# Cross-attention, self-attention and a gated mixture-of-experts block with layer norms

A Trainium2 kernel in raw Bass, and a series of changes to it. Each change is traced through the code, then its result is given.

The kernel first runs cross-attention over 16 chunks of 512 query columns, then self-attention over head pairs, then gated experts. In each chunk PE writes 32 score tiles into a ring of PSUM banks, the Scalar engine applies Exp into the eight slots of `PT`, and PE adds the weighted values into `ACC`; the semaphores `exp_filled`, `exp_free` and `pv_done` order this ring. Row maxima for coming chunks are computed in `pairS` by PE and the Vector engine, split into two parts by Pool, and placed in rows 32 and 33 of `qparts` either by `place_rows` on the sync queue or by PE and `max_move`. The prologue list `PRO` and the tables `LATER` and `BETWEEN` fix one common order of turns, `EXP_TURN` and `MAX_TURN`, which every engine uses for its counts. The sync queue also copies query and key parts into place, collects the finished sums, and loads the weights of the later stages.

## The inputs

The reference program's inputs, by name, type and shape:

~~~text
x: float32 [2, 256, 256]
ctx_1024: float32 [2, 4096, 256]
L0_xattn_w_q: float32 [256, 256]
L0_xattn_w_kv: float32 [256, 32]
L0_xattn_w_concat: float32 [256, 256]
L0_attn_W_qkv: float32 [256, 3072]
L0_attn_b_qkv: float32 [3072]
L0_attn_W_out: float32 [1024, 256]
L0_attn_b_out: float32 [256]
L0_ffn_gate_w: float32 [16, 256]
L0_ffn_gate_bias: float32 [16]
L0_ffn_Wg: float32 [16, 128, 256]
L0_ffn_Wu: float32 [16, 128, 256]
L0_ffn_Wd: float32 [16, 256, 128]
L0_ffn_Ws_g: float32 [256, 256]
L0_ffn_Ws_u: float32 [256, 256]
L0_ffn_Ws_d: float32 [256, 256]
~~~

## The kernel

This version passes the check below. Parts that the changes do not touch are left out, as marked.

~~~python
from contextlib import ExitStack
import numpy as np
import concourse.bass as bass
from concourse import mybir
ALU = mybir.AluOpType
ACT = mybir.ActivationFunctionType
AX = mybir.AxisListType.X
F32 = mybir.dt.float32
BF16 = mybir.dt.bfloat16
I32 = mybir.dt.int32
F32R = mybir.dt.float32r
P = 128
B, L, D = 2, 256, 256
S = 4096
T = B * L // P
KD = D // P
XH, XD = 16, 16
KT = S // P
CW = 512
NCH = XH * L // CW
NBLK = CW // P
QUADS = KT // 4
VW = 32
AH, AD = 16, 64
DIM = AH * AD
NPAIR = AH // 2
AQ = KD * 2 * P
VG = 512
NCYC = NPAIR * B
E, I = 16, 128
NE = 2 + E
EU = KD * 2 * P
NG, TG, TOPK = 4, 2, 4
RU, RD, RG, RH = 6, 4, 3, 3
SPLIT_UP = {3: 0, 5: 1, 7: 2, 9: 3, 11: 4, 12: 5}
SPLIT_DOWN = {5: 0, 7: 1, 9: 2}
AHEAD_D = len(SPLIT_DOWN)
EPS = 1e-5
RSQRT_MAGIC = float(0x5F3759DF)
BIG = 3.0e38
FOR_EXP, FOR_MAX = slice(0, 64), slice(64, 128)
LEAD = NBLK + 1
NPAIR_K = S // 1024
def q_place(c, i):
    c %= NCH
    return (i, XD * c) if c >= 4 else (c // 2, XD * (2 * (c % 2) + i))
def o_place(c, i):
    c %= NCH
    return (i, XD * c) if c < 6 else (c - 6, XD * (6 + i))
def sums_copies(g):
    return sum(2 if c < 6 else 4 for c in range(g % NCH + 1))
def q_copies(c):
    return sum(6 if i % NCH >= 4 else 12 for i in range(c, 0, -2))
BY_DMA = range(2, 15)
def max_parts(c):
    return (range(0, NBLK - 1), range(NBLK - 1, NBLK)) if c in BY_DMA else (range(0, NBLK),)
def parts_to(c, part):
    return sum(len(max_parts(i)) for i in range(c)) + part + 1
PRO = [("xT", 0), ("kv", 0, 0), ("qT", 0, 0), ("ks", 0, 0), ("ks", 0, 1), ("qs", 0), ("max", 0, 0, 0), ("max", 0, 1, 0),
       ("ks", 0, 2), ("ks", 0, 3), ("max", 0, 2, 0), ("max", 0, 3, 0), ("max", 0, 0, 1), ("kv", 0, 1), ("max", 0, 1, 1),
       ("max", 0, 2, 1), ("ks", 0, 4), ("ks", 0, 5), ("max", 0, 3, 1), ("max", 0, 0, 2), ("ks", 0, 6), ("ks", 0, 7),
       ("max", 0, 1, 2), ("max", 0, 2, 2), ("v", 0, 0), ("max", 0, 3, 2), ("qT", 1, 0), ("max", 0, 0, 3),
       ("v", 0, 1), ("max", 0, 1, 3), ("max", 0, 2, 3), ("xT", 1), ("max", 0, 3, 3), ("kv", 1, 0),
       ("max", 1, 0, 0), ("qT", 0, 1), ("max", 1, 0, 1), ("rows", 0), ("max", 1, 0, 2), ("qT", 1, 1), ("max", 1, 0, 3)]
LATER = {(0, 11): ("v", 1, 0), (1, 11): ("kv", 1, 1), (2, 11): ("v", 1, 1)}
NCHUNK = B * NCH
K_ROWS = (0, 48, 64, 112), (16, 80)
Q_ROWS = (0, 16, 64, 80), (48, 112)
def placed():
    at = {where: [what] for where, what in LATER.items()}
    for g in range(1, NCHUNK):
        if g not in BY_DMA:
            at.setdefault((g - 1, 30), []).append(("rows", g))
    return at
BETWEEN = placed()
AT_ONCE, APART = {3: (0, 1)}, {1: (0,), 3: (1,)}
SIDES_AT = [APART, AT_ONCE, APART, APART, APART, APART, APART, APART]
AHEAD_OF = [(c, blk, kp) for c in range(1, NCHUNK) for blk in range(NBLK) for kp in range(NPAIR_K)][NPAIR_K:]
def pair_at(g, s):
    n = (g * KT + s) // 2
    return AHEAD_OF[n] if n < len(AHEAD_OF) else None
def turns():
    exp_turn, max_turn = {}, {}
    for what in PRO:
        ring = max_turn if what[0] == "max" else exp_turn
        ring[what] = len(ring)
    for g in range(NCHUNK):
        for s in range(KT):
            for what in BETWEEN.get((g, s), ()):
                exp_turn[what] = len(exp_turn)
            exp_turn["s", g, s] = len(exp_turn)
            if s % 2 == 0 and pair_at(g, s):
                max_turn[("max", *pair_at(g, s))] = len(max_turn)
    return exp_turn, max_turn
EXP_TURN, MAX_TURN = turns()
LAST_RING = 5
WITH_NEXT = [s for s in range(3, KT - 1, LAST_RING) if s % 8 != 7]
CLOSE_AT, MEAN_AT, PARTS_AT = 0, 7, 20
BY_BATCH = 3
CYCLES = ([(p, b) for p in range(NPAIR - BY_BATCH) for b in range(B)]
          + [(p, b) for b in range(B) for p in range(NPAIR - BY_BATCH, NPAIR)])
CYCLE_OF = {pb: n for n, pb in enumerate(CYCLES)}
LAST_OF = [max(n for n, (p, b) in enumerate(CYCLES) if b == batch) for batch in range(B)]
def fills():
    at = {1: [("q", 1), ("v", 0, 2), ("k", 1), ("v", 0, 3)]}
    for n in range(2, NCYC - 6):
        at[n] = [("k" if n % 2 else "q", n // 2 + 1)]
    for p in range(NPAIR - 2, NPAIR):
        at[NCYC - 6 + p - (NPAIR - 2)] = [("q", p), ("k", p)]
    at[2].append(("v", 1, 2))
    at[4].append(("v", 1, 3))
    return at
FILLS = fills()
LAST_FILL = max(FILLS)
PJ_ORDER = [what for n in sorted(FILLS) for what in FILLS[n]]
PJ_TURN = {what: n for n, what in enumerate(PJ_ORDER)}
V_ORDER = [("v", 0, 0), ("v", 0, 1), ("v", 1, 0), ("v", 1, 1)] + [what for what in PJ_ORDER if what[0] == "v"]
AT_TURN = {n: what for what, n in EXP_TURN.items()}
HALVED = [what for what in EXP_TURN if what[0] in ("qT", "kv")]
class Chain:
    def __init__(self, eng, sem):
        self.eng, self.sem, self.n, self.extra = eng, sem, 0, 0
    def loop(self, turn, per):
        self.start, self.per, self.extra = self.n, per, turn * per
    def end(self, turns):
        assert self.n - self.start == self.per, (self.n - self.start, self.per)
        self.n += self.per * (turns - 1)
        self.extra = 0
    def step(self, ins):
        self.n += 1
        ins.then_inc(self.sem, 1)
        self.eng.wait_ge(self.sem, self.extra + self.n)
def build(nc, x, ctxT, w_q, w_kv, w_cat, w_qk, w_v, b_qkv, w_out, b_out, gate_wT, gate_b, w_up, w_down, out):
    with ExitStack() as stack:
        def sb(name, shape, dt=F32):
            return stack.enter_context(nc.sbuf_tensor(name, shape, dt))
        def sem(name):
            return stack.enter_context(nc.semaphore(name))
        bank = [stack.enter_context(nc.psum_tensor(f"bank{i}", [P, 512], F32)) for i in range(4)]
        pairS = [stack.enter_context(nc.psum_tensor(f"pairS{i}", [P, 1024], F32)) for i in range(2)]
        ACC = bank[2]
        MISC = bank[3]
        EXP = [bank[0], bank[1], MISC]
        LAST = [EXP[(EXP_TURN["s", NCHUNK - 1, 0] + i) % 3] for i in range(3)] + [
            pairS[0][:, i * 512:(i + 1) * 512] for i in range(2)]
        XB = [bank[0], bank[1]]
        OFF = pairS[1]
# ... lines 148 to 172 left out
        PT = Pb[:].rearrange("p a (c k) -> p (a c) k", k=512)
# ... lines 174 to 177 left out
        with ExitStack() as cross:
            def xb(name, shape, dt=F32):
                return cross.enter_context(nc.sbuf_tensor(name, shape, dt))
# ... lines 181 to 190 left out
            O = xb("O", [P, 2, P])
# ... lines 192 to 194 left out
            V = [xb(f"V{b}", [P, KT, VW]) for b in range(B)]
# ... lines 196 to 215 left out
        def pT_bank(u):
            return after_fills[u % 2 if u // 2 > LAST_FILL else 0]
# ... lines 218 to 258 left out
        def _(sp):
            sp.dma_start(xs[:, 0:2, :], x_dram[:, 0:2, :]).then_inc(x_in, 16)
            sp.dma_start(wkv[:], w_kv.rearrange("(k p) n -> p k n", p=P)).then_inc(wkv_in, 16)
            sp.dma_start(wq[:], w_q.rearrange("(k p) n -> p k n", p=P)).then_inc(wq_in, 16)
            def load_ctx(b, s):
                sp.dma_start(ctx[s][:], ctxT[b].rearrange("(k p) s -> p k s", p=P)[
                    :, :, s * S // 2:(s + 1) * S // 2]).then_inc(ctx_in[b][s], 16)
# ... lines 266 to 268 left out
            def place_plain():
                for dst, rows, at in ((kparts[1], slice(32, 48), 0), (qparts, slice(0, 16), CW)):
                    n = dst.shape[1] - at
                    src = accS[0][rows, :].bitcast(F32).unsqueeze(1).broadcast_to([16, n // 512, 512])
                    for r in (32, 96):
                        sp.dma_start(dst[r:r + 16, at:].bitcast(F32).rearrange("p (a n) -> p a n", n=512), src
                                     ).then_inc(plain_in, 16)
            def place_q(c):
                if c >= 3:
                    sp.wait_ge(qs_in[c % 2], 16 * q_copies(c - 2))
                at, b = c * CW, c // NCH
                for part, rows in zip((qh, ql), Q_ROWS):
                    for to in rows:
                        dst = qparts[to:to + XD, at:at + CW].bitcast(F32).rearrange("p (i n) -> p i n", i=2)
                        if c % NCH >= 4:
                            r = q_place(c, 0)[1]
                            sp.dma_start(dst, part[r:r + XD, :, b * L:(b + 1) * L].bitcast(F32)
                                         ).then_inc(qs_in[c % 2], 16)
                        else:
                            for i in range(2):
                                m, r = q_place(c, i)
                                sp.dma_start(dst[:, i, :], part[r:r + XD, m, b * L:(b + 1) * L].bitcast(F32)
                                             ).then_inc(qs_in[c % 2], 16)
            def place_k(s, tiles):
                sp.wait_ge(exp_free, EXP_TURN["kv", 1, s] + 1)
                sp.wait_ge(low_done, HALVED.index(("kv", 1, s)) + 1)
                for j in tiles:
                    at = (4 * s + j) * 512
                    for part, rows in zip((kvh, kvl), K_ROWS):
                        for to in rows:
                            sp.dma_start(kparts[1][to:to + XD, at:at + 512].bitcast(F32),
                                         part[32 * j:32 * j + XD, s, :].bitcast(F32)
                                         ).then_inc(ks_in[s], 16)
            def gather(g):
                sp.wait_ge(acc_saved, g + 1)
                if g:
                    b, c = (g - 1) // NCH, (g - 1) % NCH
                    sp.wait_ge(sums_in[b], 16 * sums_copies(g - 1))
                for j in range(1, 4):
                    sp.dma_start(quarters[:, j - 1, :], accS[g % 2][32 * j:32 * j + 32, :]).then_inc(quarters_in, 16)
            def place_sums(g):
                b = g // NCH
                cols = slice(b * L, (b + 1) * L)
                sp.wait_ge(quarters_added, g + 1)
                for dst, rows in ((numer, slice(0, XD)), (denom, slice(XD, 2 * XD))):
                    src = quarters[rows, 0, :].rearrange("p (i n) -> p i n", i=2)
                    if g % NCH < 6:
                        r = o_place(g, 0)[1]
                        sp.dma_start(dst[r:r + XD, :, cols], src).then_inc(sums_in[b], 16)
                    else:
                        for i in range(2):
                            k, r = o_place(g, i)
                            sp.dma_start(dst[r:r + XD, k, cols], src[:, i, :]).then_inc(sums_in[b], 16)
            def place_rows(c):
                for part, blocks in enumerate(max_parts(c)):
                    sp.wait_ge(mparts_ready, parts_to(c, part))
                    for blk in blocks:
                        at = c * CW + blk * P
                        for n in range(2):
                            sp.dma_start(qparts[32 + n:33 + n, at:at + P].bitcast(F32),
                                         mcols[c % 2][:, n, blk:blk + 1].bitcast(F32)).then_inc(rows_in[c % 2], 16)
            def q_parts(m, b):
                sp.wait_ge(exp_free, EXP_TURN["qT", m, b] + 1)
                sp.wait_ge(low_done, HALVED.index(("qT", m, b)) + 1)
            sp.wait_ge(plain_done, 1)
            place_plain()
            q_parts(0, 0)
            place_q(1)
            sp.wait_ge(exp_filled, EXP_TURN["kv", 0, 0] + 1)
            load_ctx(1, 0)
            sp.wait_ge(exp_filled, EXP_TURN["kv", 0, 1] + 1)
            load_ctx(1, 1)
            q_parts(1, 0)
            place_q(2)
            def load(buf, src, n, landed):
                row = src[n] if isinstance(n, int) else src[bass.ds(n, 1)].rearrange("o p n -> (o p) n")
                sp.dma_start(buf[:], row).then_inc(landed, 16)
            place_q(3)
            place_k(0, range(0, 2))
            gather(0)
            place_rows(2)
            place_q(4)
            place_sums(0)
            place_k(0, range(2, 4))
            gather(1)
            place_rows(3)
            place_q(5)
            place_sums(1)
            place_k(1, range(0, 2))
            gather(2)
            place_rows(4)
            place_q(6)
            place_sums(2)
            place_k(1, range(2, 4))
            for c in range(5, NCHUNK - 1):
                gather(c - 2)
                place_rows(c)
                if c + 2 == NCH:
                    q_parts(0, 1)
                if c + 2 == NCH + 2:
                    q_parts(1, 1)
                if c + 2 < NCHUNK:
                    place_q(c + 2)
                place_sums(c - 2)
                if c == 5:
                    sp.dma_start(wcat[:], w_cat.rearrange("(k p) n -> p k n", p=P)).then_inc(late_in, 16)
                    sp.dma_start(gwT[:], gate_wT.rearrange("(k p) n -> p k n", p=P)).then_inc(late_in, 16)
                if c == 6:
                    for i in range(2):
                        load(wA[i], w_qk, i, wA_in[i])
                if c == 7:
                    for i in range(3):
                        load(wO[i], w_out, i, wO_in[i])
                if c == 8:
                    sp.dma_start(bqkv[:], b_qkv).then_inc(late_in, 16)
                    for j in range(2):
                        sp.dma_start(bo2[:, j, :], b_out.rearrange("(o n) -> o n", o=1)).then_inc(late_in, 16)
                    sp.dma_start(gb[:], gate_b.rearrange("(o n) -> o n", o=1).broadcast_to([P, E])
                                 ).then_inc(late_in, 16)
                if c >= NCHUNK - 3:
                    load(wV[c - NCHUNK + 3], w_v, c - NCHUNK + 3, wV_in[c - NCHUNK + 3])
            for g in range(NCHUNK - 3, NCHUNK - 1):
                gather(g)
                place_sums(g)
            def load_out(p):
                sp.wait_ge(wO_used, max(CYCLE_OF[p - 3, b] for b in range(B)) + 1)
                load(wO[p % 3], w_out, p, wO_in[p % 3])
            def load_up(e):
                if e >= RU:
                    sp.wait_ge(wU_lo, e - RU + 1)
                load(wU[e % RU], w_up, e, wU_in[e % RU])
            def load_down(e):
                if e >= RD:
                    sp.wait_ge(wD_lo, e - RD + 1)
                load(wD[e % RD], w_down, e, wD_in[e % RD])
# ... lines 404 to 426 left out
        def _(pool):
            ch = Chain(pool, pool_chain)
            TT, CP = nc.gpsimd.tensor_tensor, nc.gpsimd.tensor_copy
# ... lines 430 to 436 left out
            for m, n, at in ((pickK[0], 4, K_ROWS[0]), (pickK[1], 4, K_ROWS[1]),
                             (pickQ[0], 8, Q_ROWS[0]), (pickQ[1], 8, Q_ROWS[1])):
                src = ident[:].rearrange("p (j c) -> p j c", j=n)[:, :, 0:XD]
                for c in at:
                    CP(m[:, :, c:c + XD], src)
            CP(identr[:], ident[:]).then_inc(pick_done, 1)
            ch.step(nc.gpsimd.memset(accS[0][0:64, :], 0.0))
            nc.gpsimd.memset(accS[0][32:34, :], 1.0).then_inc(plain_done, 1)
# ... lines 445 to 453 left out
            def add_quarters(g):
                pool.wait_ge(quarters_in, 48 * (g + 1))
                ch.step(TT(quarters[:, 1, :], quarters[:, 1, :], quarters[:, 2, :], ALU.add))
                ch.step(TT(quarters[:, 0, :], quarters[:, 0, :], accS[g % 2][0:2 * XD, :], ALU.add))
                TT(quarters[:, 0, :], quarters[:, 0, :], quarters[:, 1, :], ALU.add).then_inc(quarters_added, 1)
            for c in range(NCHUNK):
                for part, blocks in enumerate(max_parts(c)):
                    of = slice(blocks.start, blocks.stop)
                    pool.wait_ge(mneg_ready, parts_to(c, part))
                    if c in BY_DMA:
                        hi, lo = (mcols[c % 2][:, n, of] for n in range(2))
                        least = mneg[:, c % 2, of]
                        if c - 2 in BY_DMA:
                            pool.wait_ge(rows_in[c % 2], 128 * ((c - 2 - BY_DMA[0]) // 2 + 1))
                    else:
                        hi, lo = mparts[c % 2][:, :, 32:98:64], mparts[c % 2][:, :, 33:98:64]
                        least = mneg[:, c % 2, :].unsqueeze(2).broadcast_to([P, NBLK, 2])
                        if c >= 2 and c - 2 not in BY_DMA:
                            pool.wait_ge(exp_filled, EXP_TURN["rows", c - 2] + 1)
                    ch.step(CP(hi, least))
                    TT(lo, least, hi.bitcast(F32), ALU.subtract).then_inc(mparts_ready, 1)
# ... lines 475 to 477 left out
            def low_proj(p):
                pool.wait_ge(wA_hi, p + 1)
                TT(wAl[p % 2][:], wA[p % 2][:], wAh[p % 2][:].bitcast(F32), ALU.subtract).then_inc(wA_lo, 1)
            def low_values(g):
                pool.wait_ge(wV_hi, g + 1)
                TT(wVl[g][:], wV[g][:], wVh[g][:].bitcast(F32), ALU.subtract).then_inc(wV_lo, 1)
            def normalize(u):
                pool.wait_ge(s_rcp, u + 1)
                w = sp_[:, u % 4, :].rearrange("p (h k) -> p h k", h=2)
                TT(w, w, srd[:, u % 4, :].unsqueeze(2).broadcast_to([P, 2, L]), ALU.mult).then_inc(s_norm, 1)
            def low_up(e):
                pool.wait_ge(wU_hi, e + 1)
                TT(wUl[e % RU][:], wU[e % RU][:], wUh[e % RU][:].bitcast(F32), ALU.subtract).then_inc(wU_lo, 1)
            def low_down(e):
                pool.wait_ge(wD_hi, e + 1)
                TT(wDl[e % RD][:], wD[e % RD][:], wDh[e % RD][:].bitcast(F32), ALU.subtract).then_inc(wD_lo, 1)
# ... lines 494 to 523 left out
        def _(pe):
# ... lines 525 to 531 left out
            def norm_batch_T(n, b, dst):
                pe.wait_ge(ln_done, n)
                batch_T(xn, b, dst).then_inc(xnT_ps, 1)
            known, placed_already = [0, 0], set()
            def placed(what):
                if what[0] == "ks":
                    landed, n = ks_in[what[2] // 4], 24
                elif what[0] == "rows":
                    landed, n = rows_in[what[1] % 2], 8 * ((what[1] - BY_DMA[0]) // 2 + 1)
                else:
                    landed, n = qs_in[what[1] % 2], q_copies(what[1])
                if not placed_already:
                    pe.wait_ge(plain_in, 64)
                if (landed, n) not in placed_already:
                    placed_already.add((landed, n))
                    pe.wait_ge(landed, 16 * n)
# ... lines 548 to 556 left out
            def exp_bank(what):
                n = EXP_TURN[what]
                if n >= 3:
                    have(AT_TURN[n - 3])
                return EXP[n % 3]
# ... lines 562 to 569 left out
            def max_bank(what):
                n = MAX_TURN[what]
                if n >= 2:
                    pe.wait_ge(max_free, n - 1)
                return pairS[n % 2]
            def x_T(b):
                dst = exp_bank(("xT", b))
                pe.wait_ge(ln_done, b + 1)
                batch_T(xn, b, dst).then_inc(exp_filled, 1)
            def q_T(m, b):
# ... lines 580 to 584 left out
                for k in range(KD):
                    last = mm(dst[:, 0:L], wq[:, k, m * P:(m + 1) * P], xnT[:, k, b * L:(b + 1) * L],
                              start=(k == 0), stop=(k == KD - 1))
                last.then_inc(exp_filled, 1)
            def kv_proj(b, s):
                dst = exp_bank(("kv", b, s))
# ... lines 591 to 593 left out
                for k in range(KD):
                    for j in range(4):
                        last = mm(dst[32 * j:32 * j + 32, :], wkv[:, k, :],
                                  ctx[s][:, k, j * 512:(j + 1) * 512],
                                  start=(k == 0), stop=(k == KD - 1))
                last.then_inc(exp_filled, 1)
            def k_rows(b, t):
                dst, n, j = exp_bank(("ks", b, t)), 2 * b + t // 4, t % 4
# ... lines 602 to 604 left out
                mm(dst[:], pickK[0][:, j, :], kvh[:, n % 2, :], start=True, stop=False)
                mm(dst[:], pickK[1][:, j, :], kvl[:, n % 2, :], start=False, stop=True).then_inc(exp_filled, 1)
            def v_rows_of(b, s):
                dst, n = exp_bank(("v", b, s)), 2 * b + s
                have(("kv", b, s))
                for t in range(4):
                    cols = slice(t * P, (t + 1) * P)
                    mm(dst[:, cols], kvh[:, n % 2, cols], identr[:], start=True, stop=False)
                    last = mm(dst[:, cols], kvl[:, n % 2, cols], identr[:], start=False, stop=True)
                last.then_inc(exp_filled, 1)
            def q_rows(c):
                dst, b = exp_bank(("qs", c)), c // NCH
                for i in range(2):
# ... lines 618 to 621 left out
                    last = mm(dst[:, i * L:(i + 1) * L], pickQ[1][:, r // XD, :], ql[:, m, src],
                              start=False, stop=True)
                last.then_inc(exp_filled, 1)
            def max_rows(c):
                dst = exp_bank(("rows", c))
                pe.wait_ge(mparts_ready, parts_to(c, 0))
                for i in range(NBLK):
                    last = mm(dst[0:98, i * P:(i + 1) * P], mparts[c % 2][:, i, :], identr[:], start=True, stop=True)
                last.then_inc(exp_filled, 1)
            turn_of = {"xT": x_T, "qT": q_T, "kv": kv_proj, "ks": k_rows, "v": v_rows_of, "qs": q_rows,
                       "rows": max_rows}
            def max_ready(c, blk, kp):
                for i in range(2):
                    have(("ks", c // NCH, 2 * kp + i))
                have(("qs", c))
                return max_bank(("max", c, blk, kp))
            def max_half(c, blk, kp, i, dst, rows):
                at, k = c * CW + blk * P, (2 * kp + i) * 512
                last = mm(dst[:, i * 512:(i + 1) * 512], qparts[rows, at:at + P],
                          kparts[c // NCH][rows, k:k + 512], start=True, stop=True)
                if i:
                    last.then_inc(max_filled, 1)
            def scores(g, s, dst, rows):
                mm(dst[:], kparts[g // NCH][rows, s * P:(s + 1) * P], qparts[rows, g * CW:(g + 1) * CW],
                   start=True, stop=True).then_inc(exp_filled, 1)
            def weighted(g, v, side):
                have(("s", g, 4 * v + 3))
# ... lines 649 to 658 left out
            def sums(g, dst):
                pe.wait_ge(acc_saved, g + 1)
                for i in range(NBLK):
                    last = tr(dst[:, i * P:(i + 1) * P], accS[g % 2][:, i * P:(i + 1) * P], ident[:])
                return last
            def close_T(dst):
                pe.wait_ge(o_done, 1)
                for t in range(2):
                    last = tr(dst[:, t * P:(t + 1) * P], O[:, t, :], ident[:])
                last.then_inc(oT_ps, 1)
            def close_product(b):
                if b == 0:
                    pe.wait_ge(late_in, 16 * 6)
                pe.wait_ge(oT_done, 1 + 2 * b)
                for t in range(2):
                    for k in range(KD):
                        tok = b * L + t * P
                        last = mm((OFF[:, 512:1024] if b == 0 else MISC)[:, t * D:(t + 1) * D], numer[:, k, tok:tok + P],
                                  wcat[:, k, :], start=(k == 0), stop=(k == KD - 1))
                last.then_inc(y_ps, 1)
            pe.wait_ge(ident_done, 1)
            for what in PRO:
                if what[0] == "max":
                    dst = max_ready(*what[1:])
                    for i in range(2):
                        max_half(*what[1:], i, dst, (FOR_EXP, FOR_MAX)[i])
                else:
                    turn_of[what[0]](*what[1:])
            pe.wait_ge(const_done, 1)
            pe.wait_ge(dve_const, 1)
            for g in range(NCHUNK):
                for s in range(KT):
                    if g == NCHUNK - 1:
                        if s == MEAN_AT - 1:
                            pe.wait_ge(max_free, len(MAX_TURN))
# ... lines 694 to 718 left out
            G = NCHUNK
            PJ, SB, AOB, OUTB = [half[0], half[1]], [half[2], half[3]], XB[1], [ACC, MISC]
            def project(dst, terms):
                for k in range(KD):
                    for n, (left, right) in enumerate(terms(k)):
                        last = mm(dst, left, right, start=(k == 0 and n == 0), stop=(k == KD - 1 and n == 2))
                return last
            def rows_of(p, which, dst, cols, done):
                def terms(k):
                    c = slice((k * 2 + which) * P, (k * 2 + which + 1) * P)
                    return ((wAh[p % 2][:, c], xh[:, k, cols]), (wAh[p % 2][:, c], xl[:, k, cols]),
                            (wAl[p % 2][:, c], xh[:, k, cols]))
# ... lines 731 to 735 left out
                def terms(k):
                    c = slice(k * VG, (k + 1) * VG)
                    return ((xh[:, k, tok], wVh[g][:, c]), (xl[:, k, tok], wVh[g][:, c]), (xh[:, k, tok], wVl[g][:, c]))
                pe.wait_ge(wV_lo, g + 1)
                project(dst, terms).then_inc(v_ps, 1)
            def bank_moved(what):
                if what[0] == "v":
                    pe.wait_ge(v_moved, V_ORDER.index(what) + 1)
                else:
                    pe.wait_ge(q_moved if what[0] == "q" else k_moved, what[1] + 2)
            def fill(what):
                n = PJ_TURN[what]
# ... lines 748 to 802 left out
            def begin_out(o):
                mm(o[:], one_row[:], bo2[:].rearrange("o j n -> o (j n)"), start=True, stop=False,
                   skip_group_check=True)
# ... lines 806 to 854 left out
            GU, DB = [(half[0], half[1]), (half[2], half[3]), (bank[0], bank[1])], [ACC, MISC]
# ... lines 856 to 906 left out
        def _(act):
            A = nc.scalar.activation
            def batch_move(b, src):
                return A(xnT[:, :, b * L:(b + 1) * L], src.rearrange("p (k n) -> p k n", k=KD), ACT.Copy)
            def close_move(b):
                act.wait_ge(oT_ps, 1)
                A(numer[96:128, 1, b * L:(b + 1) * L], bank[1][96:128, 0:L], ACT.Copy).then_inc(oT_done, 1)
            def filled(what):
                n = EXP_TURN[what]
                act.wait_ge(exp_filled, n + 1)
                if what[0] == "s" and what[1] == NCHUNK - 1:
                    return LAST[what[2] % LAST_RING][:]
                return EXP[n % 3][:]
            def x_move(b):
                batch_move(b, filled(("xT", b))).then_inc(exp_free, 1)
            def q_high(m, b):
                src = filled(("qT", m, b))
                A(qh[:, m, b * L:(b + 1) * L], src[:, 0:L], ACT.Copy).then_inc(exp_free, 1)
            def kv_high(b, s):
                src = filled(("kv", b, s))
                A(kvh[:, (2 * b + s) % 2, :], src, ACT.Copy).then_inc(exp_free, 1)
            def k_move_rows(b, t):
                src = filled(("ks", b, t))
                if b + t == 0:
                    act.wait_ge(dve_const, 1)
                A(kparts[b][:, t * 512:(t + 1) * 512], src, ACT.Identity, bias=ones_at[:, 0:1]).then_inc(exp_free, 1)
            def v_move_rows(b, s):
                src = filled(("v", b, s))
# ... lines 935 to 937 left out
                A(V[b][:, s * 16:(s + 1) * 16, 0:XD].rearrange("p (j t) c -> p j t c", t=4),
                  nat[:, :, :, XD:2 * XD], ACT.Copy).then_inc(exp_free, 1)
            def q_move_rows(c):
                src = filled(("qs", c))
                A(qparts[:, c * CW:(c + 1) * CW], src, ACT.Copy).then_inc(exp_free, 1)
            def max_move(c):
                src = filled(("rows", c))
                if c == NCHUNK - 1:
                    A(qparts[96:98, c * CW:(c + 1) * CW], src[96:98, :], ACT.Copy)
                A(qparts[32:34, c * CW:(c + 1) * CW], src[32:34, :], ACT.Copy).then_inc(exp_free, 1)
            move_of = {"xT": x_move, "qT": q_high, "kv": kv_high, "ks": k_move_rows, "v": v_move_rows,
                       "qs": q_move_rows, "rows": max_move}
            def sums_move(g):
                act.wait_ge(pv_done, g * QUADS + QUADS)
                if g >= 2:
                    act.wait_ge(quarters_added, g - 1)
                A(accS[g % 2][:], ACC[:], ACT.Copy).then_inc(acc_saved, 1)
            for what in PRO:
                if what[0] != "max":
                    move_of[what[0]](*what[1:])
            for g in range(NCHUNK):
                for s in range(KT):
                    for what in BETWEEN.get((g, s), ()):
                        move_of[what[0]](*what[1:])
                    if s == 5 and g:
                        sums_move(g - 1)
                    last = g == NCHUNK - 1
                    if last and s - 1 in WITH_NEXT:
                        continue
                    both = last and s in WITH_NEXT
                    src, quad = filled(("s", g, s + both)), g * QUADS + (s + both) // 4
                    if 0 in (s % 4, (s + both) % 4) and quad >= 2:
                        act.wait_ge(pv_done, quad - 1)
                    if both:
                        A(PT[:, s % 8:s % 8 + 2, :], pairS[0][:].rearrange("p (a n) -> p a n", a=2), ACT.Exp,
                          scale=1.0 / np.sqrt(XD)).then_inc(exp_free, 2)
                    else:
                        A(PT[:, s % 8, :], src, ACT.Exp, scale=1.0 / np.sqrt(XD)).then_inc(exp_free, 1)
            PJ, SB = [half[0], half[1]], [half[2], half[3]]
            def q_move(p, cols, n, src):
                act.wait_ge(q_ps, n)
                if p >= 3:
                    act.wait_ge(s_ps, 4 * p - 8)
                A(qb[p % 3][:, cols], src[:, cols], ACT.Identity, bias=bq8[:, p:p + 1], scale=1.0 / np.sqrt(AD)
                  ).then_inc(q_moved, 1)
            def v_move(what, src):
                act.wait_ge(v_ps, V_ORDER.index(what) + 1)
                A(vn[what[1]][:, what[2], :], src, ACT.Copy).then_inc(v_moved, 1)
            def fill_move(what):
                src = PJ[PJ_TURN[what] % 2]
# ... lines 988 to 999 left out
            def out_move(n):
# ... lines 1001 to 1004 left out
                cols = slice(b * L, (b + 1) * L)
                A(aT[p % 3][:, cols], XB[1][:, cols], ACT.Identity, bias=bqkv[:, 2, p:p + 1]).then_inc(aT_done, 1)
            def high_proj(p):
                act.wait_ge(wA_in[p % 2], 16 * (p // 2 + 1))
                act.wait_ge(k_ps, p if p >= 3 else 2)
                act.wait_ge(wA_lo, p - 1)
                A(wAh[p % 2][:], wA[p % 2][:], ACT.Copy).then_inc(wA_hi, 1)
            def high_up(e):
                act.wait_ge(wU_in[e % RU], 16 * (e // RU + 1))
                if e >= RU:
                    act.wait_ge(up_ps, e - RU + 1)
                A(wUh[e % RU][:], wU[e % RU][:], ACT.Copy).then_inc(wU_hi, 1)
            def high_down(e):
                act.wait_ge(wD_in[e % RD], 16 * (e // RD + 1))
                if e >= RD:
                    act.wait_ge(down_ps, 2 * (e - RD) + 2)
                A(wDh[e % RD][:], wD[e % RD][:], ACT.Copy).then_inc(wD_hi, 1)
            def high_x(n, cols, src):
                act.wait_ge(xnT_ps, n)
                A(xh[:, :, cols], src.rearrange("p (k n) -> p k n", k=KD), ACT.Copy).then_inc(xh_done, 1)
# ... lines 1025 to 1058 left out
            G = [half[0], half[2], bank[0][:]]
            def silu(e):
                act.wait_ge(up_ps, e + 1)
                if e >= 2:
                    act.wait_ge(hT_done, e - 1)
                A(hsil[e % 2], G[e % RG], ACT.Silu).then_inc(sil_done, 1)
            def high_hidden(e):
                act.wait_ge(hT_done, e + 1)
                if e >= RH:
                    act.wait_ge(down_ps, 2 * (e - RH) + 2)
                A(hh[e % RH][:], hT[e % 2], ACT.Copy).then_inc(hT_hi, 1)
# ... lines 1070 to 1081 left out
        def _(dve):
            ch = Chain(dve, dve_chain)
            TT, TS, CP = nc.vector.tensor_tensor, nc.vector.tensor_scalar, nc.vector.tensor_copy
            STT = nc.vector.scalar_tensor_tensor
# ... lines 1086 to 1092 left out
            def norm_guess(tiles):
                c = slice(tiles[0], tiles[-1] + 1)
                ch.step(TS(rv[:, c], mv[:, c, 1], EPS, None, ALU.add))
                ch.step(TS(ry[:, c].bitcast(I32), rv[:, c].bitcast(I32), -0.5, RSQRT_MAGIC, ALU.mult, ALU.add))
# ... lines 1097 to 1102 left out
            def norm_end(tiles):
                for t in tiles:
                    ins = TS(xn[:, t, :], xs[:, t, :], mv[:, t, 0:1], ry[:, t:t + 1], ALU.subtract, ALU.mult)
                ins.then_inc(ln_done, 1)
            def layer_norm(tiles):
                norm_stats(tiles)
                norm_guess(tiles)
                norm_root(tiles, 3)
                norm_end(tiles)
            def add_batch(b, src):
                flat = xs[:].rearrange("p t d -> p (t d)")[:, b * 512:(b + 1) * 512]
                ch.step(TT(flat, src, flat, ALU.add))
            def close(b):
                dve.wait_ge(y_ps, b + 1)
                add_batch(b, OFF[:, 512:1024] if b == 0 else MISC[:])
                layer_norm(range(2 * b, 2 * b + 2))
            def divide(b):
                cols = slice(b * L, (b + 1) * L)
                dve.wait_ge(sums_in[b], 16 * sums_copies(NCHUNK - 2 if b else NCH - 1))
                ch.step(nc.vector.reciprocal(denom[:, :, cols], denom[:, :, cols]))
                TT(numer[:, :, cols], numer[:, :, cols], denom[:, :, cols], ALU.mult).then_inc(oT_done, 1)
            def high(dst, full, here, done):
                dve.wait_ge(here, 16)
                CP(dst[:], full[:]).then_inc(done, 1)
# ... lines 1127 to 1132 left out
            def x_parts(src):
                dve.wait_ge(xnT_ps, 1)
                CP(xh[:, :, 0:L], src.rearrange("p (k n) -> p k n", k=KD)).then_inc(xh_done, 1)
                x_low(1, src)
            def low_part(what):
                n = EXP_TURN[what]
                if what[0] == "qT":
                    m, cols = what[1], slice(what[2] * L, (what[2] + 1) * L)
                    dst, high, src = ql[:, m, cols], qh[:, m, cols], EXP[n % 3][:, 0:L]
                else:
                    i = (2 * what[1] + what[2]) % 2
                    dst, high, src = kvl[:, i, :], kvh[:, i, :], EXP[n % 3][:]
                dve.wait_ge(exp_free, n + 1)
                TT(dst, src, high.bitcast(F32), ALU.subtract).then_inc(low_done, 1)
            def row_max(c, blk, kp):
                n = MAX_TURN["max", c, blk, kp]
                dve.wait_ge(max_filled, n + 1)
                nc.vector.reduce_max(mxp[:, c % 2 * NBLK + blk, kp:kp + 1], pairS[n % 2][:], AX).then_inc(max_free, 1)
                if kp == NPAIR_K - 1:
                    for part, blocks in enumerate(max_parts(c)):
                        if blk == blocks[-1]:
                            block_max(c, n, blocks)
            def block_max(c, n, blocks):
# ... lines 1156 to 1159 left out
                nc.vector.tensor_reduce(out=mneg[:, c % 2, blocks.start:blocks.stop],
                                        in_=mxp[:, at + blocks.start:at + blocks.stop, :],
                                        op=ALU.max, axis=AX, negate=True).then_inc(mneg_ready, 1)
            def sums_rows(g, src, done):
                quarters = src[:, 0:512].rearrange("p (i k c) -> p i c k", i=NBLK, k=4)
                ch.step(nc.vector.reduce_sum(osum[:], quarters[:, :, 0:XD + 1, :], AX))
                ch.step(nc.vector.reciprocal(oden[:], osum[:, :, XD]))
                den = oden[:].rearrange("p (h t o) -> p h t o", t=2, o=1)
                dst = O[:, :, 96:128].rearrange("p t (h d) -> p h t d", h=2)
                TT(dst, osum[:, :, 0:XD].rearrange("p (h t) d -> p h t d", t=2), den.broadcast_to([P, 2, 2, XD]),
                   ALU.mult).then_inc(done, 1)
            dve.wait_ge(x_in, 16)
            layer_norm(range(0, 2))
            for b in range(B):
                nc.vector.memset(V[b][:, :, XD:VW], 1.0).then_inc(v_init, 1)
            dve.wait_ge(ident_done, 1)
            both = ident[:].rearrange("p (a c) -> p a c", a=2)[:, :, 32:34]
# ... lines 1177 to 1185 left out
            for g in range(NCHUNK):
                for s in range(KT):
                    if s == CLOSE_AT and g == NCHUNK - 1:
                        divide(0)
                        for i in range(2):
                            high(wAh[i], wA[i], wA_in[i], wA_hi)
                    if s == MEAN_AT and g == NCHUNK - 1:
                        close(0)
                        for i in range(2):
                            high(wVh[i], wV[i], wV_in[i], wV_hi)
                    if s == PARTS_AT and g == NCHUNK - 1:
                        x_parts(OFF[:, 0:512])
                        TS(bq8[:], bqkv[:, 0, :], 1.0 / np.sqrt(AD), None, ALU.mult).then_inc(bq_done, 1)
                        divide(1)
                    for what in BETWEEN.get((g, s), ()):
                        if what in HALVED:
                            low_part(what)
                    if s % 2 == 0 and pair_at(g, s):
                        row_max(*pair_at(g, s))
            PJ, SB = [half[0], half[1]], [half[2], half[3]]
            def k_move(p, cols, n, src):
                dve.wait_ge(k_ps, n)
                if p >= 3:
                    dve.wait_ge(s_ps, 4 * p - 8)
                TS(kTb[p % 3][:, cols], src[:, cols], bqkv[:, 1, p:p + 1], None, ALU.add).then_inc(k_moved, 1)
            def row_max(u):
                dve.wait_ge(s_ps, u + 1)
                nc.vector.tensor_reduce(out=smx[:, u % 4, :], in_=SB[u % 2].rearrange("p (h k) -> p h k", h=2),
                                        op=ALU.max, axis=AX, negate=True).then_inc(s_max, 1)
            def reciprocals(u):
                dve.wait_ge(s_exp, u + 1)
                nc.vector.reciprocal(srd[:, u % 4, :], sden[:, u % 4, :]).then_inc(s_rcp, 1)
            def pT_move(u):
                dve.wait_ge(pT_ps, u + 1)
                if u >= 2:
                    dve.wait_ge(av_ps, u // 2)
                CP(spT[:, u % 2, :], pT_bank(u)).then_inc(pT_done, 1)
            first, second = slice(0, L), slice(L, 2 * L)
            dve.wait_ge(late_in, 16 * 6)
            k_move(0, first, 1, PJ[1])
            dve.wait_ge(accT_ps, 1)
            sums_rows(NCHUNK - 1, bank[0], o_done)
            row_max(0)
            row_max(1)
            reciprocals(0)
            close(1)
            reciprocals(1)
            pT_move(0)
            x_low(2, bank[1][:])
            pT_move(1)
            k_move(0, second, 2, PJ[1])
            both = [range(0, 2), range(2, 4)]
            for n in range(1, NCYC):
# ... lines 1239 to 1272 left out
            U, DB = [half[1], half[3], bank[1][:]], [ACC, MISC]
# ... lines 1274 to 1356 left out
def kernel(x, ctx_1024, L0_xattn_w_q, L0_xattn_w_kv, L0_xattn_w_concat, L0_attn_W_qkv, L0_attn_b_qkv, L0_attn_W_out,
# ... lines 1358 to 1367 left out
    def up(w):
        return a(w).reshape(-1, I, KD, P).transpose(0, 3, 2, 1)
    def gate_up(g, u):
        return np.stack([up(g), up(u)], axis=3).reshape(-1, P, KD * 2 * I)
# ... lines 1372 to 1392 left out
    args = [nc.dram_tensor(k, v.shape, mybir.dt.from_np(v.dtype), kind="ExternalInput").ap()
            for k, v in arrays.items()]
    args.append(nc.dram_tensor("out", (B, L, D), F32, kind="ExternalOutput").ap())
# ... lines 1396 to 1399 left out
~~~

## The check

Each version is built for the chip and then run in the instruction-level simulator with its race detector on. The run must end, and the outputs must be finite and agree with the reference within bounds. A version can fail by a data race (a PSUM bank conflict among them), a semaphore race, a deadlock, NaN or inf, wrong values, a read of memory that it has not written, or a refusal by the build. The simulator fills memory that was never written with NaN and refuses most reads of bytes that still belong to an earlier tile.

## Change 1, to the kernel above

~~~diff
--- before.py
+++ after.py
@@ -39,7 +39,7 @@
 RSQRT_MAGIC = float(0x5F3759DF)
 BIG = 3.0e38
 FOR_EXP, FOR_MAX = slice(0, 64), slice(64, 128)
-LEAD = NBLK + 1
+LEAD = 5
 NPAIR_K = S // 1024
 def q_place(c, i):
     c %= NCH
@@ -60,9 +60,9 @@
        ("ks", 0, 2), ("ks", 0, 3), ("max", 0, 2, 0), ("max", 0, 3, 0), ("max", 0, 0, 1), ("kv", 0, 1), ("max", 0, 1, 1),
        ("max", 0, 2, 1), ("ks", 0, 4), ("ks", 0, 5), ("max", 0, 3, 1), ("max", 0, 0, 2), ("ks", 0, 6), ("ks", 0, 7),
        ("max", 0, 1, 2), ("max", 0, 2, 2), ("v", 0, 0), ("max", 0, 3, 2), ("qT", 1, 0), ("max", 0, 0, 3),
-       ("v", 0, 1), ("max", 0, 1, 3), ("max", 0, 2, 3), ("xT", 1), ("max", 0, 3, 3), ("kv", 1, 0),
-       ("max", 1, 0, 0), ("qT", 0, 1), ("max", 1, 0, 1), ("rows", 0), ("max", 1, 0, 2), ("qT", 1, 1), ("max", 1, 0, 3)]
-LATER = {(0, 11): ("v", 1, 0), (1, 11): ("kv", 1, 1), (2, 11): ("v", 1, 1)}
+       ("v", 0, 1), ("max", 0, 1, 3), ("max", 0, 2, 3), ("xT", 1), ("max", 0, 3, 3), ("qT", 0, 1),
+       ("max", 1, 0, 0), ("max", 1, 0, 1), ("rows", 0), ("max", 1, 0, 2), ("qT", 1, 1), ("max", 1, 0, 3), ("max", 1, 1, 0)]
+LATER = {(0, 11): ("kv", 1, 0), (1, 11): ("v", 1, 0), (2, 11): ("kv", 1, 1), (3, 11): ("v", 1, 1)}
 NCHUNK = B * NCH
 K_ROWS = (0, 48, 64, 112), (16, 80)
 Q_ROWS = (0, 16, 64, 80), (48, 112)
@@ -75,7 +75,7 @@
 BETWEEN = placed()
 AT_ONCE, APART = {3: (0, 1)}, {1: (0,), 3: (1,)}
 SIDES_AT = [APART, AT_ONCE, APART, APART, APART, APART, APART, APART]
-AHEAD_OF = [(c, blk, kp) for c in range(1, NCHUNK) for blk in range(NBLK) for kp in range(NPAIR_K)][NPAIR_K:]
+AHEAD_OF = [(c, blk, kp) for c in range(1, NCHUNK) for blk in range(NBLK) for kp in range(NPAIR_K)][LEAD:]
 def pair_at(g, s):
     n = (g * KT + s) // 2
     return AHEAD_OF[n] if n < len(AHEAD_OF) else None
@@ -330,12 +330,12 @@
             def q_parts(m, b):
                 sp.wait_ge(exp_free, EXP_TURN["qT", m, b] + 1)
                 sp.wait_ge(low_done, HALVED.index(("qT", m, b)) + 1)
+            sp.wait_ge(exp_filled, EXP_TURN["kv", 0, 0] + 1)
+            load_ctx(1, 0)
             sp.wait_ge(plain_done, 1)
             place_plain()
             q_parts(0, 0)
             place_q(1)
-            sp.wait_ge(exp_filled, EXP_TURN["kv", 0, 0] + 1)
-            load_ctx(1, 0)
             sp.wait_ge(exp_filled, EXP_TURN["kv", 0, 1] + 1)
             load_ctx(1, 1)
             q_parts(1, 0)
@@ -676,8 +676,14 @@
                         last = mm((OFF[:, 512:1024] if b == 0 else MISC)[:, t * D:(t + 1) * D], numer[:, k, tok:tok + P],
                                   wcat[:, k, :], start=(k == 0), stop=(k == KD - 1))
                 last.then_inc(y_ps, 1)
+            def keep_warm(times):
+                for _ in range(times):
+                    tr(ACC[:, 0:P], ident[:], ident[:])
             pe.wait_ge(ident_done, 1)
+            keep_warm(20)
             for what in PRO:
+                if what == ("kv", 0, 0):
+                    keep_warm(8)
                 if what[0] == "max":
                     dst = max_ready(*what[1:])
                     for i in range(2):
@@ -961,18 +967,10 @@
                         move_of[what[0]](*what[1:])
                     if s == 5 and g:
                         sums_move(g - 1)
-                    last = g == NCHUNK - 1
-                    if last and s - 1 in WITH_NEXT:
-                        continue
-                    both = last and s in WITH_NEXT
-                    src, quad = filled(("s", g, s + both)), g * QUADS + (s + both) // 4
-                    if 0 in (s % 4, (s + both) % 4) and quad >= 2:
+                    src, quad = filled(("s", g, s)), g * QUADS + s // 4
+                    if s % 4 == 0 and quad >= 2:
                         act.wait_ge(pv_done, quad - 1)
-                    if both:
-                        A(PT[:, s % 8:s % 8 + 2, :], pairS[0][:].rearrange("p (a n) -> p a n", a=2), ACT.Exp,
-                          scale=1.0 / np.sqrt(XD)).then_inc(exp_free, 2)
-                    else:
-                        A(PT[:, s % 8, :], src, ACT.Exp, scale=1.0 / np.sqrt(XD)).then_inc(exp_free, 1)
+                    A(PT[:, s % 8, :], src, ACT.Exp, scale=1.0 / np.sqrt(XD)).then_inc(exp_free, 1)
             PJ, SB = [half[0], half[1]], [half[2], half[3]]
             def q_move(p, cols, n, src):
                 act.wait_ge(q_ps, n)
~~~

The change moves ("kv", 1, 0) from PRO to LATER and shifts the entries after it, adds ("max", 1, 1, 0) to PRO, slices AHEAD_OF at LEAD, issues load_ctx(1, 0) earlier, adds keep_warm, and makes every final-chunk Exp single. Two things are to be checked: whether every chunk's max pair is issued exactly once across PRO and AHEAD_OF, and whether place_k's waits on exp_free and low_done can be met without blocking work they depend on.

`PRO` holds 16 "max" entries for chunk 0 and five for chunk 1: (1, 0, 0) to (1, 0, 3) and (1, 1, 0). The unsliced list has 15 * 16 = 240 triples, so `[LEAD:]` with 5 drops exactly those five and begins at (1, 1, 1). `pair_at` takes the remaining 235 at n = 0 to 234, ending at step 20 of chunk 14. That makes 256 pairs, each issued once. Chunk 1's last is n = 10, at step 20 of chunk 0, before ("rows", 1) at step 30.

`place_k(0, range(0, 2))` waits for turn 31 of `exp_free`, ("kv", 1, 0) at step 11 of chunk 0, and for `low_done` at 7. By then the pairs reach only chunk 1, fed by `place_q(1)`, and the projection reads `load_ctx(1, 0)`. The sync queue issues both earlier.

`place_k(1, range(0, 2))` waits for step 11 of chunk 2. Pairs there reach (3, 2, 2), fed by `place_q(3)`; `place_rows(2)` and `load_ctx(1, 1)` also precede it. No wait blocks its own supply. The single Exps still raise `exp_free` 32 times.

Verdict: it passes the check.

Result: the version passed the check.

## Change 2, to the kernel above

~~~diff
--- before.py
+++ after.py
@@ -1196,7 +1196,6 @@
                     if s == PARTS_AT and g == NCHUNK - 1:
                         x_parts(OFF[:, 0:512])
                         TS(bq8[:], bqkv[:, 0, :], 1.0 / np.sqrt(AD), None, ALU.mult).then_inc(bq_done, 1)
-                        divide(1)
                     for what in BETWEEN.get((g, s), ()):
                         if what in HALVED:
                             low_part(what)
@@ -1223,6 +1222,7 @@
             first, second = slice(0, L), slice(L, 2 * L)
             dve.wait_ge(late_in, 16 * 6)
             k_move(0, first, 1, PJ[1])
+            divide(1)
             dve.wait_ge(accT_ps, 1)
             sums_rows(NCHUNK - 1, bank[0], o_done)
             row_max(0)
~~~

The change moves divide(1) on the Vector engine from step PARTS_AT of the last chunk to just after k_move(0, first, 1, PJ[1]). Two things are to be checked: whether divide(1) finishes with numer before close_move writes its rows and close_product(1) passes its wait on oT_done, and whether nothing that k_move's wait on k_ps needs depends on divide(1).

`close_product(1)` waits for `oT_done` at `1 + 2 * b` = 3. The three increments come from `divide(0)`, `divide(1)` and `close_move(1)`, so it starts only after all of them. `divide(1)` writes every row of `numer` in batch 1's columns, also rows 96:128 that `close_move` overwrites. `close_move` waits for `oT_ps`, which `close_T` raises after `o_done`, and `o_done` comes from the last instruction of `sums_rows(NCHUNK - 1, bank[0], o_done)`. That call stands behind `divide(1)` on the Vector queue, which the Trainium skill's PSUM page calls strict FIFO. The division is finished first.

`k_move(0, first, 1, PJ[1])` waits for `k_ps` at 1. `divide(1)` feeds `close_product(1)`, whose third increment already needs `sums_rows`, and `sums_rows` stood behind this `k_move` in the kernel too. So the move puts no new condition in front of `k_ps`.

The wait inside `divide(1)` is `sums_in[1]` at 16 * 16. Chunks 8 to 13 give two copies each and chunk 14 gives four, 16 in all, issued by the sync queue from `acc_saved` and Pool's `quarters_added`.

Verdict: it passes the check.

Result: the version passed the check.

## Change 3, on top of change 1

~~~diff
--- before.py
+++ after.py
@@ -967,10 +967,18 @@
                         move_of[what[0]](*what[1:])
                     if s == 5 and g:
                         sums_move(g - 1)
-                    src, quad = filled(("s", g, s)), g * QUADS + s // 4
-                    if s % 4 == 0 and quad >= 2:
+                    last = g == NCHUNK - 1
+                    if last and s - 1 in WITH_NEXT:
+                        continue
+                    both = last and s in WITH_NEXT
+                    src, quad = filled(("s", g, s + both)), g * QUADS + (s + both) // 4
+                    if 0 in (s % 4, (s + both) % 4) and quad >= 2:
                         act.wait_ge(pv_done, quad - 1)
-                    A(PT[:, s % 8, :], src, ACT.Exp, scale=1.0 / np.sqrt(XD)).then_inc(exp_free, 1)
+                    if both:
+                        A(PT[:, s % 8:s % 8 + 2, :], pairS[0][:].rearrange("p (a n) -> p a n", a=2), ACT.Exp,
+                          scale=1.0 / np.sqrt(XD)).then_inc(exp_free, 2)
+                    else:
+                        A(PT[:, s % 8, :], src, ACT.Exp, scale=1.0 / np.sqrt(XD)).then_inc(exp_free, 1)
             PJ, SB = [half[0], half[1]], [half[2], half[3]]
             def q_move(p, cols, n, src):
                 act.wait_ge(q_ps, n)
~~~

The change makes the Scalar engine again take the final chunk's scores listed in WITH_NEXT two at a time, with one Exp over pairS[0] that raises exp_free by 2. Two things are to be checked: whether each pair s, s + 1 lies in the two halves of pairS[0] with both filled before the read, and whether the pv_done wait covers both PT slots that the Exp overwrites.

`WITH_NEXT` is range(3, 31, 5) without 23, since 23 % 8 is 7: it holds 3, 8, 13, 18 and 28. Each is 3 modulo `LAST_RING`, so s reads `LAST[3]` and s + 1 reads `LAST[4]`, the first and second 512 columns of `pairS[0]`. `filled(("s", g, s + both))` waits for the turn of s + 1. Nothing in `BETWEEN` falls in chunk 15, so the turn of s is the one before, and PE's matmuls complete in program order. Both halves are filled. The increment of 2 comes after both are read, so neither half is released early.

Slots written are 3-4, 0-1, 5-6, 2-3 and 4-5, all inside the eight of `PT`. A quad overwrites the slots of quad - 2, and `pv_done` at quad - 1 says that quad is consumed.

The pair 3, 4 opens quad 121 and waits for 120; slot 3 belongs to quad 120, already covered at step 0. The pairs 8 and 28 wait for 121 and 126. The pairs 13 and 18 lie within quads opened at single steps 12 and 16. Steps 20 and 24 are single and wait themselves.

Verdict: it passes the check.

Result: the version passed the check.

## Change 4, on top of change 3

~~~diff
--- before.py
+++ after.py
@@ -51,7 +51,7 @@
     return sum(2 if c < 6 else 4 for c in range(g % NCH + 1))
 def q_copies(c):
     return sum(6 if i % NCH >= 4 else 12 for i in range(c, 0, -2))
-BY_DMA = range(2, 15)
+BY_DMA = range(4, 15)
 def max_parts(c):
     return (range(0, NBLK - 1), range(NBLK - 1, NBLK)) if c in BY_DMA else (range(0, NBLK),)
 def parts_to(c, part):
~~~

The change starts BY_DMA at chunk 4 instead of chunk 2, so max_parts, placed and the Pool loop treat chunks 2 and 3 as "rows" chunks. Two things are to be checked: whether mcols[c % 2] holds chunk c's maxima whenever a place_rows(c) call reads it, and whether the rows_in[c % 2] counts awaited by Pool and PE match the copies that place_rows issues.

With `BY_DMA` starting at 4, Pool's loop takes the else branch for c = 2 and 3: it writes `mparts[c % 2]`. Its writes to `mcols[c % 2]` sit under `if c in BY_DMA`, so `mcols[0]` is first written for chunk 4. The sync queue still calls `place_rows(2)` after `gather(0)`. `max_parts(2)` is now one part of four blocks, and the wait is `mparts_ready` at `parts_to(2, 0)` = 3, which Pool's `mparts[0]` work for chunk 2 satisfies. The copy then reads `mcols[0][:, n, blk:blk+1]`.

Chunk 4's maxima cannot have come first. They need the queries of `place_q(4)`, which the same queue issues after `place_rows(2)`. So the copy reads `mcols[0]` while it has never been written.

The `rows_in` counts are a second fault. `place_rows(2)` adds 8 copies, 128, to `rows_in[0]`, and PE's wait for chunk 4 is 16 * 8 = 128, so chunk 2's copies satisfy it. `max_move(2)`, at step 30 of chunk 1, also writes the same `qparts` rows. Both are due later in the schedule than the read of `mcols[0]`, whose wait is met once chunk 2's last pair, at step 20 of chunk 1, has gone through Pool.

Verdict: it reads memory that it has not written, or goes out of bounds.

Result: the version read memory that it had not written, or went out of bounds.

~~~text
RuntimeError: Attempt to read data for sbuf tensor mcols0 (id: 57) accessed memory that's uninitialized
~~~
